# A change to a kernel

A Trainium2 kernel in raw Bass. Each change is traced through the code before it is run; then its result is given, and at the end why.

## The inputs

From the reference program:

~~~python
kernel_name = 'mk_xattn_seq_d2_seqx_r8_2ecdf2'
~~~

The reference program's inputs, by name, type and shape:

~~~text
x: float32 [64, 128, 128]
ctx_1024: float32 [64, 77, 128]
mask_Bx1xSxS2_ff0: float32 [64, 1, 128, 77]
mask_1x1xSxS2_ff0: float32 [1, 1, 128, 77]
mask_1xSxS2_bk1: bool [1, 128, 77]
L0_xattn_ln1_w: float32 [128]
L0_xattn_ln2_w: float32 [128]
L0_xattn_Wq: float32 [128, 1024]
L0_xattn_Wk: float32 [128, 256]
L0_xattn_Wv: float32 [128, 256]
L0_xattn_Wo: float32 [1024, 128]
L0_xattn_Wgate: float32 [128, 512]
L0_xattn_Wup: float32 [128, 512]
L0_xattn_Wdown: float32 [512, 128]
L1_xattn_position_encoding: float32 [1, 512, 128]
L1_xattn_content_bias: float32 [16, 64]
L1_xattn_position_bias: float32 [16, 64]
L1_xattn_segment_encoding: float32 [2, 16, 64]
L1_xattn_segment_bias: float32 [16, 64]
L1_xattn_Wq: float32 [128, 16, 64]
L1_xattn_Wk: float32 [128, 16, 64]
L1_xattn_Wv: float32 [128, 16, 64]
L1_xattn_Wr: float32 [128, 16, 64]
L1_xattn_Wo: float32 [128, 16, 64]
L1_xattn_ln1_gamma: float32 [128]
L1_xattn_ln1_beta: float32 [128]
L1_xattn_W1: float32 [128, 512]
L1_xattn_b1: float32 [512]
L1_xattn_W2: float32 [512, 128]
L1_xattn_b2: float32 [128]
L1_xattn_ln2_gamma: float32 [128]
L1_xattn_ln2_beta: float32 [128]
~~~

## The kernel

This version passes the check below. Parts that the changes do not touch are left out, as marked.

~~~python
from contextlib import ExitStack
import concourse.bass as bass
from concourse import mybir
F32 = mybir.dt.float32
U8 = mybir.dt.uint8
ALU = mybir.AluOpType
ACT = mybir.ActivationFunctionType
AX = mybir.AxisListType
B, S, C, H = 64, 128, 77, 128
NH, D = 16, 64
CC = NH // 2
GKV = 4
FF = 512
FC = FF // 128
J = S + C - 1
CW1 = C + 1
BANKS = [(0, 6), (6, 11), (11, 16)]
# ... lines 18 to 21 left out
EPS0, EPS1 = 1e-6, 1e-12
def at_least(eng, sem, value):
    if isinstance(value, int) and value <= 0:
        return
    eng.wait_ge(sem, value)
def upto_last(count):
    return min(count, B) if isinstance(count, int) else count
# ... lines 29 to 33 left out
        sp.nop(nofuse=True)
def by_pairs(eng, first, end, step):
    with eng.Fori(first // 2, end // 2) as half:
        for k in range(2):
            step(2 * half + (first % 2 + k), (first + k) % 2)
def active(b):
    return not isinstance(b, int) or 0 <= b < B
def steady_and_last(eng, step):
    for t in range(3):
        step(t, t % 2)
    by_pairs(eng, 3, B - 3, step)
    for t in range(B - 3, B + 2):
        step(t, t % 2)
def bcast_mid(ap, n):
    return ap.unsqueeze(1).to_broadcast([ap.shape[0], n, ap.shape[1]])
def bcast_last(ap, n):
    return ap.unsqueeze(2).to_broadcast([ap.shape[0], ap.shape[1], n])
def layer0(nc, d, x1T, ident, ps, halfneg):
    with ExitStack() as ctx:
        def sb(name, shape, dt=F32):
            return ctx.enter_context(nc.sbuf_tensor("l0_" + name, shape, dt))
# ... lines 55 to 58 left out
        wo = sb("wo", [128, CC, H])
# ... lines 60 to 64 left out
        XC = [sb(f"XC{p}", [128, 2, H]) for p in range(2)]
        XT = [sb(f"XT{p}", [128, S]) for p in range(2)]
        CT = [sb(f"CT{p}", [128, C]) for p in range(2)]
# ... lines 68 to 72 left out
        rstd = [sb(f"rstd{p}", [128, 2]) for p in range(2)]
# ... lines 74 to 76 left out
        VA = [sb(f"VA{p}", [C, GKV, D]) for p in range(2)]
# ... lines 78 to 82 left out
        P = sb("P", [128, NH, C])
        MX = sb("MX", [128, NH])
        PT = sb("PT", [C, NH, S])
        RS = sb("RS", [128, NH])
        AT = sb("AT", [128, CC, S])
# ... lines 88 to 96 left out
        HT = sb("HT", [128, FC, S])
# ... lines 98 to 107 left out
        s_ready, s_masked, s_max, s_centred, p_ready = (sem(n) for n in ("s_ready", "s_masked", "s_max", "s_centred", "p_ready"))
        pt_ready, pt_out = sem("pt_ready"), sem("pt_out")
        sum_ready, sum_inv, p_normed = sem("sum_ready"), sem("sum_inv"), sem("p_normed")
        pv_ready, at_out, wo_ready, xp_ready = sem("pv_ready"), sem("at_out"), sem("wo_ready"), sem("xp_ready")
# ... lines 112 to 117 left out
        def _(sp):
            def load(b, p):
                dma_after(sp, squared, b - 1)
                dma_after(sp, q_ready, 2 * (b - 1))
                dma_after(sp, kv_ready, b - 1)
                sp.dma_start(XC[p][:, 0, :], d["x"][b, :, :]).then_inc(x_in[p], 16)
                sp.dma_start(XC[p][0:C, 1, :], d["ctx"][b, :, :]).then_inc(x_in[p], 16)
                sp.dma_start(XT[p][:, :], d["xT"][b, :, :]).then_inc(x_in[p], 16)
                sp.dma_start(CT[p][:, :], d["ctxT"][:, b, :]).then_inc(x_in[p], 16)
# ... lines 127 to 154 left out
        def _(pe):
# ... lines 156 to 172 left out
            def weigh_values(m, p, k):
                pe.wait_ge(pt_out, 4 * m + 2 + 2 * k)
                for u in range(2):
                    g = 2 * k + u
                    mm = nc.tensor.matmul(ps[64 * u:64 * u + 64, 6 + k, :], VA[p][:, g, :],
                                          PT[:, 4 * g:4 * g + 4, :].rearrange("c n q -> c (n q)"), start=True, stop=True)
                mm.then_inc(pv_ready, 1)
# ... lines 180 to 191 left out
            def scores(f):
# ... lines 193 to 201 left out
            def project_out(m):
                pe.wait_ge(at_out, 2 * (m + 1))
                at_least(pe, hnt_out, m)
                for c in range(CC):
                    mm = nc.tensor.matmul(ps[:, 5, 0:H], AT[:, c, :], wo[:, c, :], start=(c == 0), stop=(c == CC - 1))
                mm.then_inc(wo_ready, 1)
            def transpose_normed(e):
                pe.wait_ge(hn_ready, e + 1)
                nc.tensor.transpose(ps[:, 5, 0:S], HN[:, :], ident[:, :]).then_inc(hnt_ready, 1)
# ... lines 211 to 217 left out
            def up(e):
                for k in range(FC):
                    mm = nc.tensor.matmul(ps[:, 4, k * S:(k + 1) * S], wgu[:, FF + k * 128:FF + (k + 1) * 128], HNT[:, :],
                                          start=True, stop=True)
                mm.then_inc(up_ready, 1)
            def down(e, p):
                pe.wait_ge(ht_ready, e + 1)
                for k in range(FC):
                    nc.tensor.matmul(ps[:, 3, 0:S], wd[:, k, :], HT[:, k, :], start=(k == 0), stop=False)
                nc.tensor.matmul(ps[:, 3, 0:S], XP[p][:, :], ident[:, :], start=False, stop=True).then_inc(down_ready, 1)
# ... lines 228 to 261 left out
        def _(act):
            def probs_evict(m):
                at_least(act, pv_ready, 2 * m)
                for g, bank in enumerate((6, 7, 0, 1)):
                    act.wait_ge(pt_ready, 4 * m + g + 1)
                    nc.scalar.copy(PT[:, 4 * g:4 * g + 4, :], ps[0:C, bank, :].rearrange("c (n q) -> c n q", n=4)).then_inc(pt_out, 1)
            def attn_evict(m):
                at_least(act, wo_ready, m)
                for k in range(2):
                    act.wait_ge(pv_ready, 2 * m + k + 1)
                    nc.scalar.copy(AT[:, 4 * k:4 * k + 4, :], ps[:, 6 + k, :].rearrange("c (n q) -> c n q", n=4)).then_inc(at_out, 1)
# ... lines 273 to 282 left out
            def normed_evict(e):
                act.wait_ge(hnt_ready, e + 1)
                at_least(act, up_ready, e)
                nc.scalar.copy(HNT[:, :], ps[:, 5, 0:S]).then_inc(hnt_out, 1)
# ... lines 287 to 290 left out
            def exps(f, k):
                act.wait_ge(s_centred, 2 * f + k + 1)
                nc.scalar.activation(P[:, 8 * k:8 * k + 8, :], P[:, 8 * k:8 * k + 8, :], ACT.Exp).then_inc(p_ready, 1)
# ... lines 294 to 333 left out
        def _(dve):
# ... lines 335 to 347 left out
            def normalise(f):
# ... lines 349 to 410 left out
            for p in range(2):
                last = nc.vector.memset(XC[p][:, :, :], 0.0)
# ... lines 413 to 423 left out
            nc.vector.tensor_scalar(wd[:, :, :], wd[:, :, :], 0.5, None, ALU.mult).then_inc(w_scaled, 1)
            steady_and_last(dve, step)
        @block.gpsimd
        def _(pool):
            def centre(f):
                for k in range(2):
                    pool.wait_ge(s_max, 2 * f + k + 1)
                    nc.gpsimd.tensor_tensor(P[:, 8 * k:8 * k + 8, :], P[:, 8 * k:8 * k + 8, :],
                                            bcast_last(MX[:, 8 * k:8 * k + 8], C), ALU.subtract).then_inc(s_centred, 1)
            def rope_cos(f):
                pool.wait_ge(q_out, 2 * (f + 1))
                at_least(pool, qt_ready, 2 * f)
                nc.gpsimd.tensor_tensor(QA[:, :, :], QE[:, :].rearrange("p (n d) -> p n d", d=D), bcast_mid(rope_q[:, 0:D], NH),
                                        ALU.mult).then_inc(q_cos, 1)
            def rope_sum(f):
                pool.wait_ge(q_cos, f + 1)
                pool.wait_ge(q_sin, f + 1)
                nc.gpsimd.tensor_tensor(QA[:, :, :], QA[:, :, :], QB[:, :, :], ALU.add).then_inc(q_roped, 1)
            def rope_keys(f):
# ... lines 443 to 451 left out
                nc.gpsimd.tensor_tensor(kb[:, :, h:], k[:, :, 0:h], bcast_mid(rope_k[:, D + h:], GKV), ALU.mult).then_inc(k_parts, 1)
                pool.wait_ge(k_parts, f + 1)
                nc.gpsimd.tensor_tensor(KA[:, :], KA[:, :], KB[:, :], ALU.add).then_inc(k_roped, 1)
            def rstd_x(f, p):
# ... lines 456 to 458 left out
                nc.gpsimd.tensor_tensor(rstd[p][:, :], ms[:, :], halfneg[:, 0:2], ALU.pow).then_inc(rstd_ready, 1)
# ... lines 460 to 480 left out
def prepare1(nc, d, t, ident, ones, ps):
    MT, GM, WT, U, DW, DC, ctxT = t["MT"], t["GM"], t["WT"], t["U"], t["DW"], t["DC"], t["ctxT"]
    with ExitStack() as ctx:
        def sb(name, shape, dt=F32):
            return ctx.enter_context(nc.sbuf_tensor("pr_" + name, shape, dt))
# ... lines 486 to 511 left out
        def _(pe):
# ... lines 513 to 527 left out
            pe.wait_ge(r_out, 2 * CC)
# ... lines 529 to 574 left out
        def _(dve):
            dve.wait_ge(w_in, 96)
            nc.vector.memset(U[:, :, :], 0.0).then_inc(dse_out, 0 + 1)
            nc.vector.tensor_tensor(dse[:, :], se1, se0, ALU.subtract).then_inc(small_out, 1)
            dve.wait_ge(small_out, 1)
            nc.vector.tensor_tensor(pr[:, 0, :], sbias, se0, ALU.mult)
            nc.vector.tensor_tensor(pr[:, 1, :], sbias, dse[:, :], ALU.mult).then_inc(small_out, 1)
            for c in range(CC):
                dve.wait_ge(r_ready, c + 1)
                nc.vector.tensor_scalar(rS[:, c, :], ps[:, c, 0:J], se0[:, c:c + 1], None, ALU.add).then_inc(rs_out, 1)
                nc.vector.tensor_copy(rT[:, c, :], ps[:, c, 0:J]).then_inc(r_out, 1)
            for c in range(CC):
                dve.wait_ge(r_out, c + 1)
                nc.vector.tensor_scalar(rT[:, c, :], rT[:, c, :], pb[:, c:c + 1], None, ALU.mult).then_inc(r_out, 1)
            s = 0
            for table in (GM, WT):
                for n in range(NH):
                    dve.wait_ge(step_ready, s + 1)
                    nc.vector.tensor_scalar(table[:, n, :], ps[:, s % 8, 0:J], SCALE, None, ALU.mult).then_inc(step_out, 1)
                    s += 1
            for g in range(4):
                dve.wait_ge(step_ready, s + 1)
                first = 8 * (g // 2) + g % 2
                nc.vector.tensor_scalar(MT[:, first:first + 7:2, :], ps[:, s % 8, :].rearrange("p (n h) -> p n h", n=4), SCALE, None,
                                        ALU.mult).then_inc(step_out, 1)
                s += 1
            for table in (cw, DW):
                for u in range(2):
                    dve.wait_ge(step_ready, s + 1)
                    nc.vector.tensor_scalar(table[:, u:NH:2], ps[:, s % 8, 0:CC], SCALE, None, ALU.mult).then_inc(step_out, 1)
                    s += 1
            for u in range(2):
                dve.wait_ge(step_ready, s + 1)
                nc.vector.tensor_scalar(bc[:, u:NH:2], ps[:, s % 8, 0:CC], SCALE, None, ALU.mult)
                nc.vector.tensor_scalar(DC[:, u:NH:2], ps[:, s % 8, CC:2 * CC], SCALE, None, ALU.mult).then_inc(step_out, 1)
                s += 1
            dve.wait_ge(step_out, s)
            nc.vector.tensor_tensor(WT[:, :, :], WT[:, :, :], bcast_last(bc[:, :], J), ALU.add).then_inc(consts, 1)
# ... lines 613 to 619 left out
def position_terms(nc, t, bd, x1T, ps):
    GM, WT, U = t["GM"], t["WT"], t["U"]
    with ExitStack() as ctx:
        def sb(name, shape, dt=F32):
            return ctx.enter_context(nc.sbuf_tensor("pt_" + name, shape, dt))
# ... lines 625 to 629 left out
        stored = [sem(f"stored{p}") for p in range(2)]
        block = ctx.enter_context(nc.Block())
        def loop(eng, step):
            step(0, 0)
            step(1, 1)
            by_pairs(eng, 2, S // 2, step)
        @block.scalar
        def _(act):
            def step(k, p):
                at_least(act, g_ready, 3 * (k - 1))
                nc.scalar.copy(xq[p][:, :, :], x1T[:, :, bass.ds(2 * k, 2)].rearrange("p b s -> p s b")).then_inc(xq_ready, 1)
            loop(act, step)
        @block.tensor
        def _(pe):
            def step(k, p):
                pe.wait_ge(xq_ready, k + 1)
                at_least(pe, w_added, 3 * (k - 1))
                for g, (a, z) in enumerate(BANKS):
                    nc.tensor.matmul(ps[:, 3 * p + g, 0:(z - a) * CW1], xq[p][:, :, :].rearrange("p s b -> p (s b)"),
                                     GM[:, a:z, bass.ds(S - 2 - 2 * k, CW1)], start=True, stop=True).then_inc(g_ready, 1)
            loop(pe, step)
        @block.vector
        def _(dve):
            def step(k, p):
                at_least(dve, stored[p], 16 * (k - p))
                for g, (a, z) in enumerate(BANKS):
                    dve.wait_ge(g_ready, 3 * k + g + 1)
                    nc.vector.tensor_tensor(ev[p][:, a:z, :], ps[:, 3 * p + g, 0:(z - a) * CW1].rearrange("p (n c) -> p n c", c=CW1),
                                            WT[:, a:z, bass.ds(S - 2 - 2 * k, CW1)], ALU.add).then_inc(w_added, 1)
            loop(dve, step)
        @block.gpsimd
        def _(pool):
            def step(k, p):
                pool.wait_ge(w_added, 3 * k + 3)
                nc.gpsimd.tensor_tensor(ev[p][:, :, :], ev[p][:, :, :], U[:, :, :], ALU.add).then_inc(u_added, 1)
            loop(pool, step)
        @block.sync
        def _(sp):
            def step(k, p):
                dma_after(sp, u_added, k + 1)
                for s in range(2):
                    sp.dma_start(bd[:, 2 * k + s, :], ev[p][64 * s:64 * s + 64, :, :].rearrange("b n c -> b (n c)")).then_inc(stored[p], 16)
            loop(sp, step)
            for p in range(2):
                sp.wait_ge(stored[p], 32 * (S // 4))
def layer1(nc, d, t, bd, out, x1T, ident, ps, halfneg):
    MT, DW, DC, ctxT = t["MT"], t["DW"], t["DC"], t["ctxT"]
    with ExitStack() as ctx:
        def sb(name, shape, dt=F32):
            return ctx.enter_context(nc.sbuf_tensor("l1_" + name, shape, dt))
        def sem(name):
            return ctx.enter_context(nc.semaphore("l1_" + name))
        wv = sb("wv", [128, NH * D])
        wo = sb("wo", [128, CC, H])
        w1 = sb("w1", [128, FF])
        w2 = sb("w2", [128, FC, H])
        b1 = sb("b1", [128, FC])
        rows = sb("rows", [128, 5, H])
        seg8 = sb("seg8", [128, C], U8)
        seg = sb("seg", [128, C])
        nm = sb("nm", [128, C])
        XT = [sb(f"XT{p}", [128, S]) for p in range(2)]
        CT = [sb(f"CT{p}", [128, C]) for p in range(2)]
        BD = [sb(f"BD{p}", [128, NH, CW1]) for p in range(2)]
        DS = sb("DS", [128, NH])
        T = sb("T", [128, NH, C])
        Z = sb("Z", [128, NH, 2, C])
        X1 = [sb(f"X1{p}", [128, H]) for p in range(2)]
        VA = [sb(f"VA{p}", [C, NH, D]) for p in range(2)]
        P = sb("P", [128, NH, C])
        MX = sb("MX", [128, NH])
        PT = sb("PT", [C, NH, S])
        RS = sb("RS", [128, NH])
        AT = sb("AT", [128, CC, S])
        Y = sb("Y", [128, 2, H])
        st = sb("st", [128, 2, 6])
        mv = sb("mv", [128, 2, 2])
        ve = sb("ve", [128, 2])
# ... lines 708 to 714 stand in the diff
        w_in = sem("w_in")
# ... lines 716 to 722 stand in the diff
        NW = 8
        block = ctx.enter_context(nc.Block())
        @block.sync
        def _(sp):
            def load(b, p):
                dma_after(sp, e["t_ready"], b - 1)
                v = bd[b, :, :].rearrange("(k s) e -> s k e", s=2)
                for s in range(2):
                    w = NH * CW1 - 1
                    sp.dma_start(BD[p][s:128:2, :, :].rearrange("q n c -> q (n c)")[:, 0:w], v[s, :, 1 - s:1 - s + w]).then_inc(bd_in[p], 16)
            load(0, 0)
            load(1, 1)
            for tile, n in ((wv, "wv1"), (w1, "w1"), (b1, "b1"), (seg8, "seg"), (nm, "cmask")):
                sp.dma_start(tile[:, :], d[n]).then_inc(w_in, 16)
# ... lines 737 to 766 stand in the diff
                    at_least(pe, e["s_added"], 3 * f)
                for k in range(3):
                    if part == 1:
                        pe.wait_ge(e["z_out"], 3 * f + k + 1)
                    a, z = Z_HEADS[3 * part + k]
                    for n in range(a, z):
                        w = 2 * C
# ... lines 774 to 817 stand in the diff
                else:
                    pe.wait_ge(e["s_added"], 3 * f)
# ... lines 820 to 878 stand in the diff
                if part == 0:
                    at_least(act, e["s_ready"], 3 * f)
                for k in range(3 * part, 3 * part + 3):
                    a, z = Z_HEADS[k]
                    act.wait_ge(e["z_ready"], 3 * f + k + 1)
# ... lines 884 to 898 stand in the diff
                for k in range(FC):
                    last = nc.scalar.activation(HT[:, k, :], ps[:, 6, k * S:(k + 1) * S], ACT.Relu, bias=b1[:, k:k + 1])
                last.then_inc(e["ht_out"], 1)
            def values_evict(f, p):
# ... lines 903 to 972 stand in the diff
                nc.vector.tensor_tensor(T[:, :, :], T[:, :, :], BD[p][:, :, 0:C], ALU.add).then_inc(e["t_ready"], 1)
            def add_max(f):
                at_least(dve, e["pt_ready"], 4 * f)
                at_least(dve, e["s_centred"], 3 * f)
                dve.wait_ge(e["t_ready"], f + 1)
                for k, (a, z) in enumerate(BANKS):
                    dve.wait_ge(e["s_ready"], 3 * f + k + 1)
                    nc.vector.tensor_tensor(P[:, a:z, :], ps[:, k, 0:(z - a) * C].rearrange("p (n c) -> p n c", c=C),
# ... lines 981 to 1048 stand in the diff
                    nc.gpsimd.tensor_tensor(P[:, a:z, :], P[:, a:z, :], bcast_last(MX[:, a:z], C), ALU.subtract) \
                        .then_inc(e["s_centred"], 1)
            def segments(f):
# ... lines 1052 to 1089 stand in the diff
            return ctx.enter_context(nc.sbuf_tensor(name, shape, dt))
        ps = ctx.enter_context(nc.psum_tensor("ps", [128, 8, BANK], F32))
        bd = nc.dram_tensor("bd_scratch", [B, S, NH * CW1], F32, kind="Internal").ap()
        ident = sb("ident", [128, 128])
        ones = sb("ones", [128, 128])
        halfneg = sb("halfneg", [128, 2])
        x1T = sb("x1T", [128, B, S])
        c_in = ctx.enter_context(nc.semaphore("c_in"))
        with nc.Block() as block:
            @block.sync
            def _(sp):
                sp.dma_start(ident[:, :], d["ident"]).then_inc(c_in, 16)
                sp.wait_ge(c_in, 16)
            @block.vector
            def _(dve):
                nc.vector.memset(ones[:, :], 1.0)
                nc.vector.memset(halfneg[:, :], -0.5)
        layer0(nc, d, x1T, ident, ps, halfneg)
        t = {"MT": sb("MT", [128, NH, H]), "DW": sb("DW", [128, NH]), "DC": sb("DC", [128, NH]), "ctxT": sb("ctxT", [128, B, C])}
        with nc.sbuf_tensor("GM", [128, NH, J], F32) as GM, nc.sbuf_tensor("WT", [128, NH, J], F32) as WT, \
                nc.sbuf_tensor("U", [128, NH, CW1], F32) as U:
            t.update(GM=GM, WT=WT, U=U)
            prepare1(nc, d, t, ident, ones, ps)
            position_terms(nc, t, bd, x1T, ps)
        layer1(nc, d, t, bd, out, x1T, ident, ps, halfneg)
def layouts(i):
# ... lines 1116 to 1124 left out
    d["mask"] = a["mask_Bx1xSxS2_ff0"].reshape(B, S, C)
    d["cmask"] = a["mask_1x1xSxS2_ff0"].reshape(S, C)
    d["seg"] = a["mask_1xSxS2_bk1"].reshape(S, C)
    d["wq0"] = a[L0 + "Wq"].reshape(H, NH, D)[:, order].reshape(H, NH * D)
    d["wkv0"] = np.concatenate([a[L0 + "Wk"], a[L0 + "Wv"]], axis=1)
    d["wo0"] = a[L0 + "Wo"].reshape(NH, D, H)[order].reshape(CC, 128, H).transpose(1, 0, 2)
    d["wgu"] = np.concatenate([a[L0 + "Wgate"], a[L0 + "Wup"]], axis=1)
    d["wd"] = a[L0 + "Wdown"].reshape(FC, 128, H).transpose(1, 0, 2)
    d["lns"] = np.stack([a[L0 + "ln1_w"], a[L0 + "ln2_w"]], axis=1)
    d["wqT"] = a[L1 + "Wq"].reshape(H, CC, 128).transpose(2, 1, 0)
    d["wkT"] = a[L1 + "Wk"].reshape(H, CC, 128).transpose(2, 1, 0)
    d["wr1"] = a[L1 + "Wr"].reshape(H, NH * D)
# ... lines 1137 to 1139 left out
    d["small"] = np.stack([s.reshape(CC, 128).T for s in small], axis=1)
    d["wv1"] = a[L1 + "Wv"].reshape(H, NH * D)
    d["wo1"] = a[L1 + "Wo"].reshape(H, CC, 128).transpose(2, 1, 0)
    d["w1"] = a[L1 + "W1"]
    d["w2"] = a[L1 + "W2"].reshape(FC, 128, H).transpose(1, 0, 2)
    d["b1"] = a[L1 + "b1"].reshape(FC, 128).T
    d["rows"] = np.stack([a[L1 + n] for n in ("ln1_gamma", "ln1_beta", "b2", "ln2_gamma", "ln2_beta")])
    inv = (1.0 / 10000.0 ** (np.arange(0, D, 2, dtype=np.float32) / np.float32(D))).astype(np.float32)
    ang = np.arange(S, dtype=np.float32)[:, None] * inv[None, :]
# ... lines 1149 to 1151 left out
    d["ident"] = np.eye(128, dtype=np.float32)
    return {k: np.ascontiguousarray(v) for k, v in d.items()}
def kernel(**inputs):
# ... lines 1155 to 1162 left out
    out = nc.dram_tensor("out_0_dram", (B, S, H), F32, kind="ExternalOutput").ap()
# ... lines 1164 to 1166 left out
~~~

## The check

Each version is built for the chip and then run in the instruction-level simulator with its race detector on. The run must end, and the outputs must be finite and agree with the reference within bounds. A version can fail by a data race, a semaphore race, a deadlock, NaN or inf, wrong values, a read of memory that it has not written, or a refusal by the build. The simulator fills memory that was never written with NaN and refuses most reads of bytes that still belong to an earlier tile.

## Change 1, to the kernel above

~~~diff
--- before.py
+++ after.py
@@ -708,7 +708,7 @@
         rs = sb("rs", [128, 2])
         NRM = sb("NRM", [128, 2, H])
         Z1 = sb("Z1", [128, H])
-        ZB = sb("ZB", [128, H])
+        ZB = [sb(f"ZB{p}", [128, H]) for p in range(2)]
         ZT = sb("ZT", [128, S])
         HT = sb("HT", [128, FC, S])
         OUT = [sb(f"OUT{p}", [128, H]) for p in range(2)]
@@ -716,7 +716,7 @@
         bd_in = [sem(f"bd_in{p}") for p in range(2)]
         stored = [sem(f"stored{p}") for p in range(2)]
         names = ("seg_ready xt_ready dd_ready ds_ready t_seg bd_masked t_ready z_ready z_out v_ready v_out s_ready s_added s_max "
-                 "s_centred p_ready pt_ready pt_out pt_out_v sum_ready sum_inv p_normed pv_ready at_out wo_ready "
+                 "s_centred p_ready pt_ready pt_out sum_ready sum_inv p_normed pv_ready at_out wo_ready "
                  "y_ready stat1 var1 rstd1 nrm1 z1_ready zb_ready zt_ready zt_out h_ready ht_out down_ready "
                  "w_ready stat2 var2 rstd2 nrm2 out_ready").split()
         e = {n: sem(n) for n in names}
@@ -737,30 +737,30 @@
             sp.dma_start(wo[:, :, :], d["wo1"]).then_inc(w_in, 16)
             sp.dma_start(w2[:, :, :], d["w2"]).then_inc(w_in, 16)
             sp.dma_start(rows[:, :, :], d["rows"].partition_broadcast(128)).then_inc(w_in, 16)
-            def step(b, p):
-                load(b, p)
-                store(b - 3, 1 - p)
             def store(b, p):
                 dma_after(sp, e["out_ready"], b + 1)
                 sp.dma_start(out[b, :, :], OUT[p][:, :]).then_inc(stored[p], 16)
-            load(2, 0)
-            by_pairs(sp, 3, B - 1, step)
-            step(B - 1, 1)
-            store(B - 3, 1)
-            store(B - 2, 0)
-            store(B - 1, 1)
+            def step(b, p):
+                load(b, p)
+                store(b - 5, 1 - p)
+            for b in range(2, 5):
+                load(b, b % 2)
+            step(5, 1)
+            by_pairs(sp, 6, B, step)
+            for b in range(B - 5, B):
+                store(b, b % 2)
             for p in range(2):
                 sp.wait_ge(stored[p], 16 * (B // 2))
         @block.tensor
         def _(pe):
-            def rows_and_segments(f, p, rows_of=True, more=True):
-                if rows_of:
-                    at_least(pe, e["pt_out_v"], f)
-                    at_least(pe, e["v_out"], 2 * f + 2)
-                    mm = nc.tensor.transpose(ps[:, 7, 128:256], XT[p][:, :], ident[:, :])
-                if more:
+            def rows_and_segments(f, p):
+                at_least(pe, e["zt_out"], f - 1)
+                at_least(pe, e["ds_ready"], f + 1)
+                if active(f):
+                    mm = nc.tensor.transpose(ps[:, 3, 128:256], XT[p][:, :], ident[:, :])
+                if active(f + 1):
                     pe.wait_ge(e["xt_ready"], f + 2)
-                    mm = nc.tensor.matmul(ps[:, 7, 0:NH], XT[1 - p][:, :], DW[:, :], start=True, stop=True)
+                    mm = nc.tensor.matmul(ps[:, 3, 0:NH], XT[1 - p][:, :], DW[:, :], start=True, stop=True)
                 mm.then_inc(e["dd_ready"], 1)
             def fold_context(f, part):
                 if part == 0:
@@ -774,44 +774,6 @@
                         mm = nc.tensor.matmul(ps[:, k, (n - a) * w:(n - a + 1) * w], MT[:, n, :],
                                               ctxT[:, bass.ds(f, 2), :].rearrange("p b c -> p (b c)"), start=True, stop=True)
                     mm.then_inc(e["z_ready"], 1)
-            def transpose_probs(m, groups):
-                if groups[0] == 0:
-                    at_least(pe, e["at_out"], 2 * m)
-                    at_least(pe, e["w_ready"], m - 1)
-                for g in groups:
-                    bank = (3, 4, 5, 7)[g]
-                    pe.wait_ge(e["p_normed"], 3 * m + min(g + 1, 3))
-                    if g >= 2:
-                        pe.wait_ge(e["v_out"], min(2 * m + g + 1, 2 * B) if isinstance(m, int) else 2 * m + g + 1)
-                    if g == 3:
-                        pe.wait_ge(e["ds_ready"], m + 2)
-                    for n in range(4 * g, 4 * g + 4):
-                        mm = nc.tensor.transpose(ps[0:C, bank, (n % 4) * S:(n % 4 + 1) * S], P[:, n, :], ident[:, :])
-                    mm.then_inc(e["pt_ready"], 1)
-            def transpose_normed(b):
-                pe.wait_ge(e["z1_ready"], b + 1)
-                nc.tensor.transpose(ps[:, 6, 0:S], Z1[:, :], ident[:, :]).then_inc(e["zt_ready"], 1)
-            def up(b):
-                pe.wait_ge(e["zt_out"], b + 1)
-                for k in range(FC):
-                    mm = nc.tensor.matmul(ps[:, 6, k * S:(k + 1) * S], w1[:, k * 128:(k + 1) * 128], ZT[:, :], start=True, stop=True)
-                mm.then_inc(e["h_ready"], 1)
-            def weigh_values(m, p, k):
-                pe.wait_ge(e["pt_out"], 3 * m + 2 + k)
-                if k == 1:
-                    pe.wait_ge(e["pt_out_v"], m + 1)
-                for c in range(4 * k, 4 * k + 4):
-                    for u in range(2):
-                        mm = nc.tensor.matmul(ps[64 * u:64 * u + 64, 3 + k, (c % 4) * S:(c % 4 + 1) * S], VA[p][:, 2 * c + u, :],
-                                              PT[:, 2 * c + u, :], start=True, stop=True)
-                mm.then_inc(e["pv_ready"], 1)
-            def values(f, p):
-                at_least(pe, e["w_ready"], f - 2)
-                at_least(pe, e["pt_out"], 3 * (f - 1))
-                pe.wait_ge(e["ds_ready"], f + 1)
-                for k, bank in enumerate((5, 7)):
-                    nc.tensor.matmul(ps[0:C, bank, :], CT[p][:, :], wv[:, k * 512:(k + 1) * 512], start=True, stop=True) \
-                        .then_inc(e["v_ready"], 1)
             def scores(f, p):
                 if p == 0:
                     pe.wait_ge(e["z_out"], 3 * f + 6)
@@ -820,59 +782,85 @@
                 for k, (a, z) in enumerate(BANKS):
                     nc.tensor.matmul(ps[:, k, 0:(z - a) * C], XT[p][:, :], Z[:, a:z, p, :],
                                      start=True, stop=True).then_inc(e["s_ready"], 1)
+            def values(f, p):
+                at_least(pe, e["at_out"], 2 * f)
+                for k in range(2):
+                    nc.tensor.matmul(ps[0:C, 4 + k, :], CT[p][:, :], wv[:, k * 512:(k + 1) * 512], start=True, stop=True) \
+                        .then_inc(e["v_ready"], 1)
+            def transpose_probs(m):
+                pe.wait_ge(e["ds_ready"], m + 2)
+                for g, bank in enumerate((3, 4, 5, 3)):
+                    pe.wait_ge(e["p_normed"], 3 * m + min(g + 1, 3))
+                    if g == 1:
+                        pe.wait_ge(e["v_out"], 2 * (m + 1))
+                    if g == 3:
+                        pe.wait_ge(e["pt_out"], 4 * m + 1)
+                    for n in range(4 * g, 4 * g + 4):
+                        mm = nc.tensor.transpose(ps[0:C, bank, (n % 4) * S:(n % 4 + 1) * S], P[:, n, :], ident[:, :])
+                    mm.then_inc(e["pt_ready"], 1)
+            def weigh_values(m, p, k):
+                pe.wait_ge(e["pt_out"], 4 * m + 2 + 2 * k)
+                for c in range(4 * k, 4 * k + 4):
+                    for u in range(2):
+                        mm = nc.tensor.matmul(ps[64 * u:64 * u + 64, 4 + k, (c % 4) * S:(c % 4 + 1) * S], VA[p][:, 2 * c + u, :],
+                                              PT[:, 2 * c + u, :], start=True, stop=True)
+                mm.then_inc(e["pv_ready"], 1)
+            def project_out(m):
+                pe.wait_ge(e["at_out"], 2 * (m + 1))
+                at_least(pe, e["w_ready"], m - 1)
+                for c in range(CC):
+                    mm = nc.tensor.matmul(ps[:, 7, 0:H], AT[:, c, :], wo[:, c, :], start=(c == 0), stop=(c == CC - 1))
+                mm.then_inc(e["wo_ready"], 1)
+            def transpose_normed(b):
+                pe.wait_ge(e["z1_ready"], b + 1)
+                nc.tensor.transpose(ps[:, 3, 0:S], Z1[:, :], ident[:, :]).then_inc(e["zt_ready"], 1)
+            def up(b):
+                pe.wait_ge(e["zt_out"], b + 1)
+                at_least(pe, e["ht_out"], b)
+                for k in range(FC):
+                    mm = nc.tensor.matmul(ps[:, 6, k * S:(k + 1) * S], w1[:, k * 128:(k + 1) * 128], ZT[:, :], start=True, stop=True)
+                mm.then_inc(e["h_ready"], 1)
             def down(b):
                 pe.wait_ge(e["ht_out"], b + 1)
+                pe.wait_ge(e["y_ready"], upto_last(b + 2))
                 at_least(pe, e["w_ready"], b)
                 for k in range(FC):
-                    mm = nc.tensor.matmul(ps[:, 5, 0:H], HT[:, k, :], w2[:, k, :], start=(k == 0), stop=(k == FC - 1))
+                    mm = nc.tensor.matmul(ps[:, 7, 0:H], HT[:, k, :], w2[:, k, :], start=(k == 0), stop=(k == FC - 1))
                 mm.then_inc(e["down_ready"], 1)
-            def project_out(m, p):
-                pe.wait_ge(e["at_out"], 2 * (m + 1))
-                for c in range(CC):
-                    mm = nc.tensor.matmul(ps[:, 6, 0:H], AT[:, c, :], wo[:, c, :], start=(c == 0), stop=(c == CC - 1))
-                mm.then_inc(e["wo_ready"], 1)
-            def step(t, p, front=True, mid=True, end=True, more=True):
-                if front:
+            def step(t, p):
+                if active(t):
+                    transpose_probs(t)
+                if p == 1 and active(t + 1):
+                    fold_context(t + 1, 1)
+                if active(t):
+                    weigh_values(t, p, 0)
+                    weigh_values(t, p, 1)
+                if active(t - 1):
+                    transpose_normed(t - 1)
+                if active(t - 2):
+                    down(t - 2)
+                if active(t + 1):
+                    scores(t + 1, 1 - p)
+                if active(t + 1) or active(t + 2):
+                    rows_and_segments(t + 1, 1 - p)
+                if active(t - 1):
+                    up(t - 1)
+                if active(t + 1):
                     values(t + 1, 1 - p)
-                    if p == 1:
-                        fold_context(t + 1, 0)
-                if mid:
-                    transpose_probs(t, (0, 1, 2))
-                if end:
-                    transpose_normed(t - 1)
-                if mid:
-                    transpose_probs(t, (3,))
-                if front and p == 1:
-                    fold_context(t + 1, 1)
-                if mid:
-                    weigh_values(t, p, 0)
-                if end:
-                    up(t - 1)
-                if mid:
-                    weigh_values(t, p, 1)
-                if front:
-                    scores(t + 1, 1 - p)
-                    rows_and_segments(t + 1, 1 - p, more=more)
-                if end:
-                    down(t - 1)
-                if mid:
-                    project_out(t, p)
+                if active(t):
+                    project_out(t)
+                if p == 0 and active(t + 2):
+                    fold_context(t + 2, 0)
             pe.wait_ge(w_in, 16 * NW)
-            rows_and_segments(-1, 1, rows_of=False)
-            step(-1, 1, mid=False, end=False)
-            step(0, 0, end=False)
-            step(1, 1)
-            step(2, 0)
-            by_pairs(pe, 3, B - 3, step)
-            step(B - 3, 1)
-            step(B - 2, 0, more=False)
-            step(B - 1, 1, front=False)
-            step(B, 0, front=False, mid=False)
+            for t in range(-3, 0):
+                step(t, t % 2)
+            steady_and_last(pe, step)
         @block.scalar
         def _(act):
             def fetch(f, p):
                 if not isinstance(f, int) or f >= 2:
                     act.wait_ge(e["dd_ready"], f)
+                    act.wait_ge(e["v_ready"], 2 * (f - 1))
                 nc.scalar.copy(XT[p][:, :], x1T[:, f, :])
                 nc.scalar.copy(CT[p][:, :], ctxT[:, f, :]).then_inc(e["xt_ready"], 1)
             def fold_evict(f, part):
@@ -884,15 +872,23 @@
                     nc.scalar.copy(Z[:, a:z, :, :].rearrange("p n b c -> p (n b c)"), ps[:, k % 3, 0:(z - a) * 2 * C]) \
                         .then_inc(e["z_out"], 1)
             def probs_evict(m):
-                for g, bank in enumerate((3, 4, 5)):
+                at_least(act, e["pv_ready"], 2 * m)
+                for g, bank in enumerate((3, 4, 5, 3)):
                     act.wait_ge(e["pt_ready"], 4 * m + g + 1)
-                    if g == 0:
-                        at_least(act, e["pv_ready"], 2 * m)
                     nc.scalar.copy(PT[:, 4 * g:4 * g + 4, :], ps[0:C, bank, :].rearrange("c (n q) -> c n q", n=4)).then_inc(e["pt_out"], 1)
+            def attn_evict(m):
+                at_least(act, e["wo_ready"], m)
+                for k in range(2):
+                    act.wait_ge(e["pv_ready"], 2 * m + k + 1)
+                    nc.scalar.copy(AT[:, 4 * k:4 * k + 4, :], ps[:, 4 + k, :].rearrange("c (n q) -> c n q", n=4)).then_inc(e["at_out"], 1)
             def normed_evict(b):
                 act.wait_ge(e["zt_ready"], b + 1)
                 at_least(act, e["h_ready"], b)
-                nc.scalar.copy(ZT[:, :], ps[:, 6, 0:S]).then_inc(e["zt_out"], 1)
+                nc.scalar.copy(ZT[:, :], ps[:, 3, 0:S]).then_inc(e["zt_out"], 1)
+            def exps(f):
+                for k, (a, z) in enumerate(BANKS):
+                    act.wait_ge(e["s_centred"], 3 * f + k + 1)
+                    nc.scalar.activation(P[:, a:z, :], P[:, a:z, :], ACT.Exp).then_inc(e["p_ready"], 1)
             def relu(b):
                 act.wait_ge(e["h_ready"], b + 1)
                 at_least(act, e["down_ready"], b)
@@ -903,70 +899,32 @@
                 at_least(act, e["pv_ready"], 2 * (f - 1))
                 for k in range(2):
                     act.wait_ge(e["v_ready"], 2 * f + k + 1)
-                    nc.scalar.copy(VA[p][:, 8 * k:8 * k + 8, :], ps[0:C, 5 + 2 * k, :].rearrange("c (n d) -> c n d", d=D)).then_inc(e["v_out"], 1)
-            def exps(f):
-                for k, (a, z) in enumerate(BANKS):
-                    act.wait_ge(e["s_centred"], 3 * f + k + 1)
-                    nc.scalar.activation(P[:, a:z, :], P[:, a:z, :], ACT.Exp).then_inc(e["p_ready"], 1)
-            def attn_evict(m):
-                at_least(act, e["wo_ready"], m)
-                for k in range(2):
-                    act.wait_ge(e["pv_ready"], 2 * m + k + 1)
-                    nc.scalar.copy(AT[:, 4 * k:4 * k + 4, :], ps[:, 3 + k, :].rearrange("c (n q) -> c n q", n=4)).then_inc(e["at_out"], 1)
-            def step(t, p, front=True, mid=True, end=True, more=True):
-                if front and more:
-                    fetch(t + 2, p)
-                if front:
+                    nc.scalar.copy(VA[p][:, 8 * k:8 * k + 8, :], ps[0:C, 4 + k, :].rearrange("c (n d) -> c n d", d=D)).then_inc(e["v_out"], 1)
+            def step(t, p):
+                if active(t):
+                    probs_evict(t)
+                if p == 1 and active(t + 1):
+                    fold_evict(t + 1, 1)
+                if active(t):
+                    attn_evict(t)
+                if active(t - 1):
+                    normed_evict(t - 1)
+                if active(t + 1):
+                    exps(t + 1)
+                if active(t - 1):
+                    relu(t - 1)
+                if active(t + 1):
                     values_evict(t + 1, 1 - p)
-                    if p == 1:
-                        fold_evict(t + 1, 0)
-                if mid:
-                    probs_evict(t)
-                if front and p == 1:
-                    fold_evict(t + 1, 1)
-                if end:
-                    normed_evict(t - 1)
-                    relu(t - 1)
-                if mid:
-                    attn_evict(t)
-                if front:
-                    exps(t + 1)
+                if active(t + 3):
+                    fetch(t + 3, 1 - p)
+                if p == 0 and active(t + 2):
+                    fold_evict(t + 2, 0)
             act.wait_ge(w_in, 16 * NW)
-            fetch(0, 0)
-            step(-1, 1, mid=False, end=False)
-            step(0, 0, end=False)
-            step(1, 1)
-            step(2, 0)
-            by_pairs(act, 3, B - 3, step)
-            step(B - 3, 1)
-            step(B - 2, 0, more=False)
-            step(B - 1, 1, front=False)
-            step(B, 0, front=False, mid=False)
+            for t in range(-3, 0):
+                step(t, t % 2)
+            steady_and_last(act, step)
         @block.vector
         def _(dve):
-            def rows_and_segments(f, p, rows_of=True, more=True):
-                dve.wait_ge(e["dd_ready"], f + 2)
-                if more:
-                    at_least(dve, e["t_seg"], f + 1)
-                    last = nc.vector.tensor_tensor(DS[:, :], ps[:, 7, 0:NH], DC[:, :], ALU.add)
-                if rows_of:
-                    at_least(dve, e["y_ready"], f - 1)
-                    last = nc.vector.tensor_copy(X1[p][:, :], ps[:, 7, 128:256])
-                last.then_inc(e["ds_ready"], 1)
-            def probs_evict(m):
-                dve.wait_ge(e["pt_ready"], 4 * (m + 1))
-                at_least(dve, e["pv_ready"], 2 * m)
-                nc.vector.tensor_copy(PT[:, 12:16, :], ps[0:C, 7, :].rearrange("c (n q) -> c n q", n=4)).then_inc(e["pt_out_v"], 1)
-            def normalise(f):
-                for k, (a, z) in enumerate(BANKS):
-                    dve.wait_ge(e["p_ready"], 3 * f + k + 1)
-                    at_least(dve, e["p_normed"], 3 * f)
-                    nc.vector.tensor_reduce(RS[:, a:z], P[:, a:z, :], AX.X, ALU.add).then_inc(e["sum_ready"], 1)
-                    dve.wait_ge(e["sum_ready"], 3 * f + k + 1)
-                    nc.vector.reciprocal(RS[:, a:z], RS[:, a:z]).then_inc(e["sum_inv"], 1)
-                    dve.wait_ge(e["sum_inv"], 3 * f + k + 1)
-                    nc.vector.tensor_tensor(P[:, a:z, :], P[:, a:z, :], bcast_last(RS[:, a:z], C), ALU.mult) \
-                        .then_inc(e["p_normed"], 1)
             def add_positions(f, p):
                 dve.wait_ge(e["t_seg"], f + 1)
                 dve.wait_ge(e["bd_masked"], f + 1)
@@ -981,68 +939,83 @@
                                             T[:, a:z, :], ALU.add).then_inc(e["s_added"], 1)
                     dve.wait_ge(e["s_added"], 3 * f + k + 1)
                     nc.vector.tensor_reduce(MX[:, a:z], P[:, a:z, :], AX.X, ALU.max).then_inc(e["s_max"], 1)
-            def layer_norm(k, b, source_ready, outp, done, scale_row, shift_row):
-                stat, var, rstd, nrm = (e[n + str(k + 1)] for n in ("stat", "var", "rstd", "nrm"))
-                dve.wait_ge(source_ready, b + 1)
-                at_least(dve, stat, 2 * b)
-                nc.vector.bn_stats(st[:, k, :], Y[:, k, :]).then_inc(stat, 1)
-                dve.wait_ge(stat, 2 * b + 1)
-                dve.nop(nofuse=True)
-                nc.vector.bn_aggr(mv[:, k, :], st[:, k, :]).then_inc(stat, 1)
-                dve.wait_ge(stat, 2 * b + 2)
-                nc.vector.tensor_scalar(ve[:, k:k + 1], mv[:, k, 1:2], EPS1, None, ALU.add).then_inc(var, 1)
-                nc.vector.scalar_tensor_tensor(NRM[:, k, :], Y[:, k, :], mv[:, k, 0:1], rows[:, scale_row, :],
-                                               ALU.subtract, ALU.mult).then_inc(nrm, 1)
-                dve.wait_ge(nrm, b + 1)
-                dve.wait_ge(rstd, b + 1)
-                nc.vector.scalar_tensor_tensor(outp, NRM[:, k, :], rs[:, k:k + 1], rows[:, shift_row, :],
-                                               ALU.mult, ALU.add).then_inc(done, 1)
-            def norm1(m, p):
-                dve.wait_ge(e["wo_ready"], m + 1)
-                nc.vector.tensor_tensor(Y[:, 0, :], ps[:, 6, 0:H], X1[p][:, :], ALU.add).then_inc(e["y_ready"], 1)
-                at_least(dve, e["zt_ready"], m)
-                at_least(dve, e["zb_ready"], m)
-                layer_norm(0, m, e["y_ready"], Z1[:, :], e["z1_ready"], 0, 1)
-            def mlp_residual(b):
+            def rows_and_segments(f, p):
+                dve.wait_ge(e["dd_ready"], f + 2)
+                if active(f + 1):
+                    at_least(dve, e["t_seg"], f + 1)
+                    last = nc.vector.tensor_tensor(DS[:, :], ps[:, 3, 0:NH], DC[:, :], ALU.add)
+                if active(f):
+                    at_least(dve, e["y_ready"], f - 1)
+                    last = nc.vector.tensor_copy(X1[p][:, :], ps[:, 3, 128:256])
+                last.then_inc(e["ds_ready"], 1)
+            def normalise(f):
+                for k, (a, z) in enumerate(BANKS):
+                    dve.wait_ge(e["p_ready"], 3 * f + k + 1)
+                    at_least(dve, e["p_normed"], 3 * f)
+                    nc.vector.tensor_reduce(RS[:, a:z], P[:, a:z, :], AX.X, ALU.add).then_inc(e["sum_ready"], 1)
+                    dve.wait_ge(e["sum_ready"], 3 * f + k + 1)
+                    nc.vector.reciprocal(RS[:, a:z], RS[:, a:z]).then_inc(e["sum_inv"], 1)
+                    dve.wait_ge(e["sum_inv"], 3 * f + k + 1)
+                    nc.vector.tensor_tensor(P[:, a:z, :], P[:, a:z, :], bcast_last(RS[:, a:z], C), ALU.mult) \
+                        .then_inc(e["p_normed"], 1)
+            def mlp_residual(b, p):
                 dve.wait_ge(e["down_ready"], b + 1)
                 dve.wait_ge(e["zb_ready"], b + 1)
-                nc.vector.tensor_tensor(Y[:, 1, :], ps[:, 5, 0:H], ZB[:, :], ALU.add).then_inc(e["w_ready"], 1)
-            def norm2(b, p):
-                at_least(dve, stored[p], 8 * (b - p))
-                layer_norm(1, b, e["w_ready"], OUT[p][:, :], e["out_ready"], 3, 4)
-            def step(t, p, front=True, mid=True, end=True, more=True):
-                if mid:
-                    probs_evict(t)
-                if front:
-                    add_positions(t + 1, 1 - p)
+                nc.vector.tensor_tensor(Y[:, 1, :], ps[:, 7, 0:H], ZB[p][:, :], ALU.add).then_inc(e["w_ready"], 1)
+            def attn_residual(m, p):
+                dve.wait_ge(e["wo_ready"], m + 1)
+                nc.vector.tensor_tensor(Y[:, 0, :], ps[:, 7, 0:H], X1[p][:, :], ALU.add).then_inc(e["y_ready"], 1)
+            def norms(m, p):
+                which = [(k, b) for k, b in ((0, m), (1, m - 2)) if active(b)]
+                stat, var, rstd, nrm = ([e[f"{n}{k + 1}"] for k in range(2)] for n in ("stat", "var", "rstd", "nrm"))
+                for k, b in which:
+                    dve.wait_ge((e["y_ready"], e["w_ready"])[k], b + 1)
+                    at_least(dve, stat[k], 2 * b)
+                    nc.vector.bn_stats(st[:, k, :], Y[:, k, :]).then_inc(stat[k], 1)
+                for k, b in which:
+                    dve.wait_ge(stat[k], 2 * b + 1)
+                    dve.nop(nofuse=True)
+                    nc.vector.bn_aggr(mv[:, k, :], st[:, k, :]).then_inc(stat[k], 1)
+                for k, b in which:
+                    dve.wait_ge(stat[k], 2 * b + 2)
+                    nc.vector.tensor_scalar(ve[:, k:k + 1], mv[:, k, 1:2], EPS1, None, ALU.add).then_inc(var[k], 1)
+                for k, b in which:
+                    nc.vector.scalar_tensor_tensor(NRM[:, k, :], Y[:, k, :], mv[:, k, 0:1], rows[:, 3 * k, :],
+                                                   ALU.subtract, ALU.mult).then_inc(nrm[k], 1)
+                for k, b in which:
+                    if k == 0:
+                        at_least(dve, e["zt_ready"], b)
+                        at_least(dve, e["zb_ready"], b)
+                        to, done = Z1, e["z1_ready"]
+                    else:
+                        at_least(dve, stored[p], 8 * (b - p))
+                        to, done = OUT[p], e["out_ready"]
+                    dve.wait_ge(nrm[k], b + 1)
+                    dve.wait_ge(rstd[k], b + 1)
+                    nc.vector.scalar_tensor_tensor(to[:, :], NRM[:, k, :], rs[:, k:k + 1], rows[:, 3 * k + 1, :],
+                                                   ALU.mult, ALU.add).then_inc(done, 1)
+            def step(t, p):
+                if active(t + 1):
                     add_max(t + 1)
-                if end:
-                    mlp_residual(t - 1)
-                if front:
-                    rows_and_segments(t + 1, 1 - p, more=more)
+                if active(t - 2):
+                    mlp_residual(t - 2, p)
+                if active(t + 1) or active(t + 2):
+                    rows_and_segments(t + 1, 1 - p)
+                if active(t + 1):
                     normalise(t + 1)
-                if mid:
-                    norm1(t, p)
-                if end:
-                    norm2(t - 1, 1 - p)
+                if active(t):
+                    attn_residual(t, p)
+                norms(t, p)
+                if active(t + 2):
+                    add_positions(t + 2, p)
             dve.wait_ge(w_in, 16 * NW)
             nc.vector.tensor_copy(seg[:, :], seg8[:, :])
             nc.vector.tensor_scalar(nm[:, :], nm[:, :], -1e30, None, ALU.mult).then_inc(e["seg_ready"], 1)
-            rows_and_segments(-1, 1, rows_of=False)
-            step(-1, 1, mid=False, end=False)
-            step(0, 0, end=False)
-            step(1, 1)
-            step(2, 0)
-            by_pairs(dve, 3, B - 3, step)
-            step(B - 3, 1)
-            step(B - 2, 0, more=False)
-            step(B - 1, 1, front=False)
-            step(B, 0, front=False, mid=False)
+            for t in range(-3, 0):
+                step(t, t % 2)
+            steady_and_last(dve, step)
         @block.gpsimd
         def _(pool):
-            def masked_positions(f, p):
-                pool.wait_ge(bd_in[p], 16 * (f - p) + 32)
-                nc.gpsimd.tensor_tensor(BD[p][:, :, 0:C], BD[p][:, :, 0:C], bcast_mid(nm[:, :], NH), ALU.add).then_inc(e["bd_masked"], 1)
             def centre(f):
                 for k, (a, z) in enumerate(BANKS):
                     pool.wait_ge(e["s_max"], 3 * f + k + 1)
@@ -1052,38 +1025,34 @@
                 pool.wait_ge(e["ds_ready"], f + 1)
                 at_least(pool, e["s_added"], 3 * f)
                 nc.gpsimd.tensor_tensor(T[:, :, :], bcast_mid(seg[:, :], NH), bcast_last(DS[:, :], C), ALU.mult).then_inc(e["t_seg"], 1)
+            def masked_positions(f, p):
+                pool.wait_ge(bd_in[p], 16 * (f - p) + 32)
+                nc.gpsimd.tensor_tensor(BD[p][:, :, 0:C], BD[p][:, :, 0:C], bcast_mid(nm[:, :], NH), ALU.add).then_inc(e["bd_masked"], 1)
             def rstd(k, b):
                 pool.wait_ge(e[f"var{k + 1}"], b + 1)
                 nc.gpsimd.tensor_tensor(rs[:, k:k + 1], ve[:, k:k + 1], halfneg[:, 0:1], ALU.pow).then_inc(e[f"rstd{k + 1}"], 1)
-            def residual_bias(m):
+            def residual_bias(m, p):
                 pool.wait_ge(e["z1_ready"], m + 1)
-                at_least(pool, e["w_ready"], m)
-                nc.gpsimd.tensor_tensor(ZB[:, :], Z1[:, :], rows[:, 2, :], ALU.add).then_inc(e["zb_ready"], 1)
-            def step(t, p, front=True, mid=True, end=True, more=True):
-                if front:
+                at_least(pool, e["w_ready"], m - 1)
+                nc.gpsimd.tensor_tensor(ZB[p][:, :], Z1[:, :], rows[:, 2, :], ALU.add).then_inc(e["zb_ready"], 1)
+            def step(t, p):
+                if active(t + 1):
                     centre(t + 1)
-                if mid:
+                if active(t + 2):
+                    segments(t + 2)
+                if active(t):
                     rstd(0, t)
-                if end:
-                    rstd(1, t - 1)
-                if mid:
-                    residual_bias(t)
-                if front and more:
-                    masked_positions(t + 2, p)
-                    segments(t + 2)
+                if active(t - 2):
+                    rstd(1, t - 2)
+                if active(t):
+                    residual_bias(t, p)
+                if active(t + 3):
+                    masked_positions(t + 3, 1 - p)
             pool.wait_ge(w_in, 16 * NW)
             pool.wait_ge(e["seg_ready"], 1)
-            masked_positions(0, 0)
-            segments(0)
-            step(-1, 1, mid=False, end=False)
-            step(0, 0, end=False)
-            step(1, 1)
-            step(2, 0)
-            by_pairs(pool, 3, B - 3, step)
-            step(B - 3, 1)
-            step(B - 2, 0, more=False)
-            step(B - 1, 1, front=False)
-            step(B, 0, front=False, mid=False)
+            for t in range(-3, 0):
+                step(t, t % 2)
+            steady_and_last(pool, step)
 def build(nc, d, out):
     with ExitStack() as ctx:
         def sb(name, shape, dt=F32):
~~~

### Trace

1. Hunks, in order.
 - `ZB` becomes two tiles of [128, H]; semaphore `pt_out_v` is dropped.
 - Sync: stores lag loads by 5, with new trip bounds.
 - Tensor: every step function but `fold_context` and `scores` is changed. Banks are now 3,4,5,3 for probabilities, 4/5 for values and PV, 3 for rows, segments and Z1 transpose, 6 for `up`, and 7 for `down` and `project_out`.
 - Scalar: `probs_evict` takes all four groups, `fetch` runs 3 ahead and gains a `v_ready` wait, `normed_evict` reads bank 3.
 - Vector: PT eviction is removed, the two norms are interleaved in `norms`, `mlp_residual` lags 2, `add_positions` runs 2 ahead.
 - GpSimd: `masked_positions` runs 3 ahead, `residual_bias` uses `ZB[p]`, `rstd(1, t-2)`.

2. Trips. `range(-3, 0)` gives parities 1,0,1. `steady_and_last` runs 0,1,2, then `Fori(1, 30)`, which covers t=3..60 with parity 1,0, then 61..65. In the loop `active` is True for everything. The furthest index is `fetch(t + 3)` at t=60, which is 63, and the earliest is t-2=1 at t=3. Both are in range. `fold_context(t + 2, 0)` at t=60 gives pair 62, and its part 1 at t=61 gives 62 again. Nothing is skipped or doubled.

3. Sync counts. Loads: 0, 1, 2..4, 5, then `Fori(3, 32)` gives 6..63. Stores: 0 at step 5, 1..58 in the loop, 59..63 after. That is 32 per parity, or 512, matching `16 * (B // 2)`. `OUT[p]` for b waits `stored[p] >= 8*(b-p)`: b=2 needs 16, which is store 0. At t=3, b=1, p=1 the value is 0 and is already met.

4. Is there a hang through sync? `masked_positions(t+3)` in pool step t needs load(t+3), which needs `t_ready >= t+2`, that is `add_positions(t+1)` from vector step t-1. Ahead of it in the queue stands store(t-3), needing `out_ready >= t-2`, also from vector step t-1. First trips: masked(2) at t=-1 needs `t_ready >= 1`, from vector step -2. No cycle.

5. Prologue. Scalar step -3 does fetch(0), with no wait. Tensor step -2 does `rows_and_segments(-1, 1)`, waiting `xt_ready >= 1`, then fold(0,0). Vector step -2 waits `dd_ready >= 1`, writes DS, and `ds_ready` becomes 1. Pool segments(0) waits 1, and `add_positions(0)` follows. Tensor step -1: fold(0,1), scores(0) with `z_out >= 6`, rows(0) with `xt_ready >= 2` from fetch(1) in scalar step -2, values(0). fetch(2) then waits `dd_ready >= 2` and `v_ready >= 2`, both produced. This closes.

6. Bank 3 has four uses in a step; is each separated from the next?
 - `transpose_probs(t)` waits `ds_ready >= t+2`, which is the vector read after rows(t).
 - Group 3 waits `pt_out >= 4m+1`, the eviction of group 0.
 - `transpose_normed(t-1)` follows `weigh_values(t, p, 1)`, which waited `pt_out >= 4t+4`.
 - rows(t+1) waits `zt_out >= f-1 = t`, the eviction of Z1T(t-1).
 
 At t=0 there is no Z1T and the wait is skipped. At t=64, Z1T(63) follows the completed step 63. For m=63, `ds_ready` needs 65, and rows ran for f=-1..63, 65 times.

7. Banks 4 and 5. `values(t+1)` waits `at_out >= 2t+2`. `transpose_probs` group 1 waits `v_out >= 2(m+1)`, covering both banks before groups 1 and 2. PV k=0 waits 4m+2 (groups 0,1 evicted, heads 0..7); k=1 waits 4m+4 (heads 8..15). Bank 4 is free after group 1, bank 5 after group 2. PV is read by `attn_evict`, whose `at_out` gates the next values. No same-bank overlap is left.

8. Bank 7. `down(t-2)` waits `y_ready >= t`, the read of project_out(t-1). `project_out(t)` waits `w_ready >= t-1`, the read of down(t-2). Can project_out(1) overwrite bank 7 before `attn_residual(0)` reads it, since no `down` runs at t=1? `transpose_normed(0)` earlier in step 1 waits `z1_ready >= 1`, and Z1(0) is computed after the vector engine waited `y_ready >= 1`. That orders it. At b=63 `upto_last(65)` gives 64, reachable.

9. Bank 6: `up` waits `ht_out >= b`, the last relu read. Banks 0..2: even scores wait `z_out >= 3f+6`, odd wait `s_added >= 3f`; `fold_context(t+2, 0)` waits `s_added >= 3t+6`. Z is overwritten only after `s_ready >= 3f`.

10. `fetch(t+3)` overwrites XT/CT[1-p] holding t+1. Readers are the segment product of rows(t), scores(t+1), rows(t+1) and values(t+1). `dd_ready >= t+3` is rows(t+1), and scores precede it; the Trainium skill's page on TensorE says matmuls complete in program order. `v_ready >= 2(f-1) = 2t+4` is both halves of values(t+1). The CT read order that scores/rows alone would miss is covered by that new wait.

11. SBUF values. PT: `pv_ready >= 2m`. AT: `wo_ready >= m`. VA[p]: `pv_ready >= 2(f-1)`. P: `add_max` waits `pt_ready >= 4f`. T: `segments` waits `s_added >= 3f`. DS: `t_seg >= f+1`. X1[p]: `y_ready >= f-1`. ZB[p] is rewritten at m after `w_ready >= m-1`, the read by mlp_residual(m-2), same parity. HT: `down_ready >= b`; ZT: `h_ready >= b`. All hold.

12. Interleaved `norms`. Each k has its own slices of st, mv, ve, rs, NRM and its own semaphores. bn_aggr waits 2b+1, and variance and NRM follow 2b+2. The final operation waits `nrm` and `rstd`; the stale-scalar hazard that the skill's VectorE page warns of, here mv read by the NRM operation, is covered by the wait at 2b+2. Both variances are issued before either rstd wait, matching pool order `rstd(0, t)`, `rstd(1, t-2)`. At t=64 and 65 only k=1 runs, b=62 and 63.

13. Does the middle trip cycle, t=10? Vector add_max(11) needs probs(10) transposed and scores(11), behind down(8) on tensor. down(8) needs relu(8) (scalar step 9) and `y_ready >= 10` (vector step 9). mlp_residual(8) then frees project_out(10). exps(11) needs only centre(11); relu(9) needs up(9), after rows(11), which needs xt_ready 13 from scalar step 9. attn_residual(10) needs project_out(10), after values(11), needing attn_evict(10). `zt_ready >= 10` is tensor step 10, `zb_ready >= 10` is pool step 9. No back edge.

14. Build matters. ZB adds 512 B per partition; the layer's tiles plus x1T, ctxT and MT come to roughly 135 KiB, far below the limit. No GpSimd instruction touches PSUM. `pt_out_v` has no remaining user among the printed lines. X1 transpose and DS matmul use disjoint columns of bank 3 and neither accumulates.

15. Weighing. No fault was found. The riskiest new access is bank 7 shared by `down` and `project_out`, closed by `y_ready` at `upto_last(b + 2)` and `w_ready` at m-1, and at t=1 by `z1_ready`. The forecast is a pass; what remains is a subtle ordering of same-engine reuse.

Verdict before the run: it passes the check (chance of passing: 89 in 100).

### Result

The version passed the check.

## Why change 1 passed

A near version failed with a data race:

~~~text
PsumBankConflict: PSUM bank conflict (core 0): DVE READ(ps) and the earlier PE WRITE(ps) both use PSUM bank 7, partitions 0-31, and nothing orders them: the earlier instruction is PE instruction #5053 and engine DVE is only synchronized with PE instructions through #5043.
Prior Instruction I-3171 :  PE Matmult out=[dt.float32@ps_set+3584:[[4096, 128], [1, 128]]] in=[dt.float32@l1_wo_set+896:[[1024, 128], [1, 128]], dt.float32@l1_AT_set+896:[[1024, 128], [1, 128]]] start_tensor_calc=False stop_tensor_calc=True tile_size=(128, 128) tile_position=(0, 0)  update:S[l1_wo_ready]++1
[cut]
~~~

From that version to this one (the hunks that bear on the fault; one other is left out):

~~~diff
--- before.py
+++ after.py
@@ -756,10 +755,11 @@
         def _(pe):
             def rows_and_segments(f, p):
+                at_least(pe, e["zt_out"], f - 1)
                 at_least(pe, e["ds_ready"], f + 1)
                 if active(f):
-                    mm = nc.tensor.transpose(ps[:, 7, ROW], XT[p][:, :], ident[:, :])
+                    mm = nc.tensor.transpose(ps[:, 3, 128:256], XT[p][:, :], ident[:, :])
                 if active(f + 1):
                     pe.wait_ge(e["xt_ready"], f + 2)
-                    mm = nc.tensor.matmul(ps[:, 7, SEG], XT[1 - p][:, :], DW[:, :], start=True, stop=True)
+                    mm = nc.tensor.matmul(ps[:, 3, 0:NH], XT[1 - p][:, :], DW[:, :], start=True, stop=True)
                 mm.then_inc(e["dd_ready"], 1)
             def fold_context(f, part):
@@ -789,4 +789,5 @@
                         .then_inc(e["v_ready"], 1)
             def transpose_probs(m):
+                pe.wait_ge(e["ds_ready"], m + 2)
                 for g, bank in enumerate((3, 4, 5, 3)):
                     pe.wait_ge(e["p_normed"], 3 * m + min(g + 1, 3))
@@ -807,11 +808,11 @@
             def project_out(m):
                 pe.wait_ge(e["at_out"], 2 * (m + 1))
-                at_least(pe, e["zt_out"], m)
+                at_least(pe, e["w_ready"], m - 1)
                 for c in range(CC):
-                    mm = nc.tensor.matmul(ps[:, 7, ONE], AT[:, c, :], wo[:, c, :], start=(c == 0), stop=(c == CC - 1))
+                    mm = nc.tensor.matmul(ps[:, 7, 0:H], AT[:, c, :], wo[:, c, :], start=(c == 0), stop=(c == CC - 1))
                 mm.then_inc(e["wo_ready"], 1)
             def transpose_normed(b):
                 pe.wait_ge(e["z1_ready"], b + 1)
-                nc.tensor.transpose(ps[:, 7, ONE], Z1[:, :], ident[:, :]).then_inc(e["zt_ready"], 1)
+                nc.tensor.transpose(ps[:, 3, 0:S], Z1[:, :], ident[:, :]).then_inc(e["zt_ready"], 1)
             def up(b):
                 pe.wait_ge(e["zt_out"], b + 1)
@@ -822,7 +823,8 @@
             def down(b):
                 pe.wait_ge(e["ht_out"], b + 1)
+                pe.wait_ge(e["y_ready"], upto_last(b + 2))
                 at_least(pe, e["w_ready"], b)
                 for k in range(FC):
-                    mm = nc.tensor.matmul(ps[:, 7, MLP], HT[:, k, :], w2[:, k, :], start=(k == 0), stop=(k == FC - 1))
+                    mm = nc.tensor.matmul(ps[:, 7, 0:H], HT[:, k, :], w2[:, k, :], start=(k == 0), stop=(k == FC - 1))
                 mm.then_inc(e["down_ready"], 1)
             def step(t, p):
@@ -883,5 +885,5 @@
                 act.wait_ge(e["zt_ready"], b + 1)
                 at_least(act, e["h_ready"], b)
-                nc.scalar.copy(ZT[:, :], ps[:, 7, ONE]).then_inc(e["zt_out"], 1)
+                nc.scalar.copy(ZT[:, :], ps[:, 3, 0:S]).then_inc(e["zt_out"], 1)
             def exps(f):
                 for k, (a, z) in enumerate(BANKS):
@@ -942,8 +944,8 @@
                 if active(f + 1):
                     at_least(dve, e["t_seg"], f + 1)
-                    last = nc.vector.tensor_tensor(DS[:, :], ps[:, 7, SEG], DC[:, :], ALU.add)
+                    last = nc.vector.tensor_tensor(DS[:, :], ps[:, 3, 0:NH], DC[:, :], ALU.add)
                 if active(f):
                     at_least(dve, e["y_ready"], f - 1)
-                    last = nc.vector.tensor_copy(X1[p][:, :], ps[:, 7, ROW])
+                    last = nc.vector.tensor_copy(X1[p][:, :], ps[:, 3, 128:256])
                 last.then_inc(e["ds_ready"], 1)
             def normalise(f):
@@ -960,8 +962,8 @@
                 dve.wait_ge(e["down_ready"], b + 1)
                 dve.wait_ge(e["zb_ready"], b + 1)
-                nc.vector.tensor_tensor(Y[:, 1, :], ps[:, 7, MLP], ZB[p][:, :], ALU.add).then_inc(e["w_ready"], 1)
+                nc.vector.tensor_tensor(Y[:, 1, :], ps[:, 7, 0:H], ZB[p][:, :], ALU.add).then_inc(e["w_ready"], 1)
             def attn_residual(m, p):
                 dve.wait_ge(e["wo_ready"], m + 1)
-                nc.vector.tensor_tensor(Y[:, 0, :], ps[:, 7, ONE], X1[p][:, :], ALU.add).then_inc(e["y_ready"], 1)
+                nc.vector.tensor_tensor(Y[:, 0, :], ps[:, 7, 0:H], X1[p][:, :], ALU.add).then_inc(e["y_ready"], 1)
             def norms(m, p):
                 which = [(k, b) for k, b in ((0, m), (1, m - 2)) if active(b)]
@@ -996,8 +998,8 @@
                 if active(t + 1):
                     add_max(t + 1)
+                if active(t - 2):
+                    mlp_residual(t - 2, p)
                 if active(t + 1) or active(t + 2):
                     rows_and_segments(t + 1, 1 - p)
-                if active(t - 2):
-                    mlp_residual(t - 2, p)
                 if active(t + 1):
                     normalise(t + 1)
~~~

Bank 7 could most easily have broken: the tensor engine writes it in `down` and `project_out`, while the vector engine reads it in `mlp_residual` and `attn_residual`. `project_out(m)` has `at_least(pe, e["w_ready"], m - 1)`, so the read of `down(m-2)` is over. `down(b)` has `pe.wait_ge(e["y_ready"], upto_last(b + 2))`, so the read of `project_out(b+1)` is over. When no `down` runs at t=1, the `z1_ready` wait in `transpose_normed(0)` orders the first attention read.

In the near version bank 7 also held the row transpose (`ROW`), the segment product (`SEG`) and the Z1 transpose, which used the same slice `ONE` as `project_out`. Its `project_out` waited `zt_out`, which shows that the scalar engine had read Z1's transpose and, through `z1_ready`, that the previous `attn_residual` was over, but not that `mlp_residual(m-2)` or the vector read of `rows_and_segments(m+1)` was. The message names `PE Matmult` from `l1_wo` and `l1_AT` at `ps_set+3584` (3584 = 7 × 512, bank 7), unordered with a vector read of the same bank. The read's line is cut off. It is likely `mlp_residual` or `rows_and_segments`, since `attn_residual` waits `wo_ready`. This version moves the latter to bank 3 and makes `project_out` wait for the former.

The deciding rule is in the message and the Trainium skill's PSUM page: two engines may not touch one bank and quadrant at once, whatever the columns, so they must be ordered by bank.

On a chip. No chip run of this version is shown, and a pass in the simulator leaves that open.

The trace in hindsight. The forecast was right. Step 8 decided it: it gives both bank 7 waits and the t=1 case where no `down` runs. Step 6 closes the other half, the bank 3 uses, with `ds_ready`, `zt_out` and `pt_out`. The counts in steps 2, 3, 10 and 13 recount correctly, among them trips 3 to 60, 32 stores per parity and `fetch(12)` in scalar step 9. The pass settles for this simulated run the doubts about a cycle (steps 4, 13) and space (step 14).

To carry over. When tiles in one PSUM bank are regrouped or steps are reordered across engines, check before each TensorE write that every other engine's earlier read anywhere in that bank is covered by a wait, including first trips where a usual stage is absent.
